# A change to a kernel

A Trainium2 kernel in raw Bass. Each change is traced through the code before it is run; then its result is given, and at the end why.

## The inputs

From the reference program:

~~~python
kernel_name = 'mk_seq_postln_d1_jaxref_r4_a4bc7a'
~~~

The reference program's inputs, by name, type and shape:

~~~text
L0_attn_x: float32 [8, 2048, 256]
L0_attn_W_in: float32 [256, 1024]
L0_attn_conv_w: float32 [512, 1, 4]
L0_attn_conv_b: float32 [512]
L0_attn_W_xproj: float32 [512, 33]
L0_attn_A_log: float32 [512, 16]
L0_attn_D: float32 [512]
L0_attn_W_out: float32 [512, 256]
L0_ffn_w_gate: float32 [704, 256]
L0_ffn_w_up: float32 [704, 256]
L0_ffn_w_down: float32 [256, 704]
~~~

## The kernel

This version passes the check below. Parts that the changes do not touch are left out, as marked.

~~~python
from contextlib import ExitStack
import concourse.bass as bass
from concourse import mybir
ALU = mybir.AluOpType
ACT = mybir.ActivationFunctionType
AX_X = mybir.AxisListType.X
F32 = mybir.dt.float32
F32R = mybir.dt.float32r
BF16 = mybir.dt.bfloat16
I32 = mybir.dt.int32
P = 128
TPS = 4
ST = TPS * P
EPS = 1e-5
QB = 16
TWO22 = 4194304.0
TIE = 1.0 - 2.0 ** -24
HALF_STEP = 1.5 * TWO22
NO_SIGN = 0x7FFFFFFF
def at_least(eng, sem, value):
    if isinstance(value, int) and value <= 0:
        return
    eng.wait_ge(sem, value)
def capped(value, top):
    return min(value, top) if isinstance(value, int) else value
def block_kernel(nc, x, W_in, conv_w, conv_b, W_xproj, D_skip, W_out, w_gate, w_up, w_down, out):
    B, L, DM = x.shape
    DI = W_in.shape[1] // 2
    NS = (W_xproj.shape[1] - 1) // 2
    NX = W_xproj.shape[1]
    KC = conv_w.shape[2]
    FF = w_gate.shape[0]
    KM = DM // P
    NB = DI // P
    SPS = L // ST
    NSUP = B * SPS
    NT = NSUP * TPS
    FC = FF // P
    FR = FF - FC * P
    H3 = 3 * NS
    QX = DM // QB
    QH = FF // QB
# ... lines 43 to 46 left out
    with ExitStack() as ctx:
        def sb(name, shape, dt=F32):
            return ctx.enter_context(nc.sbuf_tensor(name, shape, dt))
        def sem(name):
            return ctx.enter_context(nc.semaphore(name))
# ... lines 52 to 55 left out
        wd_hi = sb("wd_hi", [P, FC + 1, DM], F32R)
        wd_lo = sb("wd_lo", [P, FC + 1, DM], F32R)
        wout = sb("wout", [P, NB, DM])
        wxp = sb("wxp", [P, NB, NX])
# ... lines 60 to 62 left out
        ident = sb("ident", [P, P])
# ... lines 64 to 72 left out
        xps = sb("xps", [P, KC - 1 + ST])
        hist = sb("hist", [P, NB, KC - 1])
        acc = sb("acc", [P, ST])
        xcs = sb("xcs", [P, 2, ST])
# ... lines 77 to 94 left out
        xqT = sb("xqT", [P, 2 * KM, P], F32R)
# ... lines 96 to 98 left out
        hqT = sb("hqT", [P, 2 * (FC + 1), P], F32R)
# ... lines 100 to 106 left out
        pgu = ctx.enter_context(nc.psum_tensor("pgu", [P, 3 * 512], F32))
        pa = ctx.enter_context(nc.psum_tensor("pa", [P, 512], F32))
        pb = ctx.enter_context(nc.psum_tensor("pb", [P, 512], F32))
        pc = ctx.enter_context(nc.psum_tensor("pc", [P, 512], F32))
        pd = ctx.enter_context(nc.psum_tensor("pd", [P, 512], F32))
        pe_ = ctx.enter_context(nc.psum_tensor("pe_", [P, 512], F32))
# ... lines 113 to 126 left out
        xt_l = sem("xt_l")
        xp_pe = sem("xp_pe")
        xp_copied = sem("xp_copied")
        hist_set = sem("hist_set")
        tap_done = sem("tap_done")
        conv = sem("conv")
        xc_ready = sem("xc_ready")
        xc_saved = [sem("xc_saved0"), sem("xc_saved1")]
        xct_pe = sem("xct_pe")
        xct_copied = sem("xct_copied")
        ssm_pe = sem("ssm_pe")
        ssm_added = sem("ssm_added")
# ... lines 139 to 146 left out
        h_added = sem("h_added")
        h_link = sem("h_link")
        h_ready = sem("h_ready")
        ct_pe = sem("ct_pe")
        ct_ready = sem("ct_ready")
        y_pe = sem("y_pe")
        yd_done = sem("yd_done")
# ... lines 154 to 156 left out
        r_done = sem("r_done")
# ... lines 158 to 166 left out
        xq_pe = sem("xq_pe")
        xqT_hi = sem("xqT_hi")
# ... lines 169 to 176 left out
        hqT_hi = sem("hqT_hi")
        hqT_lo = sem("hqT_lo")
        dn_pe = sem("dn_pe")
# ... lines 180 to 187 left out
        NWEIGHTS = 11
        flat_sz = szr[:, :, :, :].rearrange("p a b c -> p (a b c)")
        flat_xc = xcr[:, :, :, :].rearrange("p a b c -> p (a b c)")
        GW = (FC + 1) * DM
# ... lines 192 to 199 left out
        def blocks(ap):
            return ap.rearrange("p (n k) -> p n k", k=QB)
        def spread(ap):
            return ap.unsqueeze(2).broadcast_to([P, ap.shape[1], QB])
# ... lines 204 to 218 left out
        def wait_apart(eng, *waits):
            waits = [(sm, v if isinstance(v, int) else eng.to_reg(v)) for sm, v in waits
                     if not (isinstance(v, int) and v <= 0)]
            eng.wait_ge(id_ready, 2)
            for sm, v in waits:
                eng.wait_ge(sm, v)
        def exists(number, top=NT):
            return not isinstance(number, int) or 0 <= number < top
        def ring_place(s, j):
            if j > 0:
                return j - 1, s
            return NB - 1, ((s + SPS - 1) % SPS if isinstance(s, int) else s - 1)
        def late_y(j, s):
            return j == 0 and isinstance(s, int) and s == 0
        def tail_here(j, s, sg):
            return exists(sg - 1, NSUP) and j == (0 if late_y(0, s) else 1)
        block = ctx.enter_context(nc.Block())
        @block.sync
        def _(q):
            q.dma_start(raw_in.rearrange("p (k n) -> p k n", k=KM),
                        W_in.rearrange("(k p) n -> p k n", p=P)).then_inc(w_landed, 16)
            for raw, w in ((raw_g, w_gate), (raw_u, w_up)):
                v = raw.rearrange("p (c k) -> p c k", c=FC + 1)
                q.dma_start(v[:, 0:FC, :], w[0:FC * P, :].rearrange("(c p) k -> p c k", p=P))\
                    .then_inc(w_landed, 16)
                q.dma_start(v[0:FR, FC, :], w[FC * P:FF, :]).then_inc(w_landed, 16)
            q.dma_start(raw_d.rearrange("p (m k) -> p m k", m=KM),
                        w_down.rearrange("(m p) k -> p m k", p=P)).then_inc(w_landed, 16)
            q.dma_start(wout[:, :, :], W_out.rearrange("(c p) n -> p c n", p=P)).then_inc(w_landed, 16)
            q.dma_start(wxp[:, :, :], W_xproj.rearrange("(c p) n -> p c n", p=P)).then_inc(w_landed, 16)
            q.dma_start(cw[:, :, :], conv_w.rearrange("(c p) a k -> p c (a k)", p=P)).then_inc(w_landed, 16)
            with nc.allow_non_contiguous_dma(reason="512 values, once"):
# ... lines 251 to 253 left out
            def body(i, sg, b, s):
                for j in range(TPS):
                    u, w = 4 * sg + j, 4 * i + j
                    v, to, tz = u - 1, w - 4, w - 8
                    if exists(to + 1):
                        at_least(q, r_done, to)
                        q.dma_start(xres[:, (j + 1) % 2, :], xtile[to + 1])\
                            .then_inc(xres_landed[(j + 1) % 2], 16)
                    if j == 1 and exists(sg, NSUP) and not (isinstance(sg, int) and sg == NSUP - 1):
                        q.wait_ge(xt_pe, 2 * sg + 2)
                        q.dma_start(xin[:, :, :], xf[sg + 1]).then_inc(xin_landed, 16)
                    if exists(v):
                        jb, sb_ = ring_place(s, j)
                        wait_apart(q, (xc_ready, v + 1), (yd_done, w))
                        q.dma_start(xcr[:, jb, sb_, :], xcs[:, jb % 2, :]).then_inc(xc_saved[jb % 2], 16)
                    if exists(tz):
                        q.wait_ge(out_ready, tz + 1)
                        q.dma_start(of[tz], outb[:, j % 2, :]).then_inc(out_saved[j % 2], 16)
            walk(body, q.Fori, last=2)
            for k in range(2):
                q.wait_ge(out_saved[k], 16 * (NT // 2))
        @block.gpsimd
        def _(pool):
            pool.memset(ident[:, :], 0.0).then_inc(id_zero, 1)
            pool.wait_ge(id_zero, 1)
            pool.affine_select(out=ident[:, :], in_=ident[:, :], compare_op=ALU.not_equal, fill=1.0,
# ... lines 280 to 286 left out
            def gate(i, j, s, w):
                pool.wait_ge(yd_done, w + 1)
                pool.wait_ge(z_ready, w + 1)
                pool.tensor_tensor(g[:, s % 2, j, :], g[:, s % 2, j, :], szr[:, j, s, :], ALU.mult)\
                    .then_inc(g_ready, 1)
            def body(i, sg, b, s):
                for j in range(TPS):
                    u, w = 4 * sg + j, 4 * i + j
                    v, to, tx, tg, td, tz = u - 1, w - 4, w - 5, w - 6, w - 7, w - 8
                    p1, p2 = exists(sg, NSUP), exists(i, NSUP)
                    if p2 and not late_y(j, s):
                        gate(i, j, s, w)
                    if exists(tx):
                        pool.wait_ge(xq_link, 6 * tx + 6)
                        at_least(pool, xq_pe, tx)
                        pool.tensor_tensor(blocks(xqs[:, :]), blocks(xnq[:, :]), spread(qsx[:, 1, :]),
                                           ALU.mult).then_inc(xprod_done, 1)
                    if j == 0 and exists(v):
                        st = sg - 1
                        wait_apart(pool, (ssm_added, 4 * st + 4), (ct_pe, st))
                        c_in = ssm[:, :, 1 + NS:NX]
                        c2 = ccat[:, :, :].rearrange("p t (a n) -> p t a n", a=3)
                        pool.tensor_copy(c2[:, :, 0, :].bitcast(F32R), c_in)
                        pool.tensor_copy(c2[:, :, 2, :].bitcast(F32R), c_in).then_inc(cc_hi, 1)
                        pool.wait_ge(cc_hi, st + 1)
                        pool.tensor_tensor(c2[:, :, 1, :].bitcast(F32R), c_in, c2[:, :, 0, :], ALU.subtract)\
                            .then_inc(cc_ready, 1)
                    if exists(to):
                        wait_apart(pool, (mv1_done, to + 1), (r1_ready, to))
                        pool.tensor_scalar(rs1[:, :], mv1[:, 1:2], EPS, None, ALU.add).then_inc(rs1_eps, 1)
                        pool.wait_ge(rs1_eps, to + 1)
                        pool.tensor_tensor(rs1[:, :], rs1[:, :], nhalf[:, :], ALU.pow).then_inc(rs1_done, 1)
                        wait_apart(pool, (rs1_done, to + 1))
                        pool.tensor_scalar(nm1[:, :], mv1[:, 0:1], rs1[:, :], -1.0, ALU.mult, ALU.mult)\
                            .then_inc(nm1_done, 1)
                    if p1:
                        wait_apart(pool, (conv, 3 * u))
                        if isinstance(s, int) and s == 0:
                            pool.memset(xps[:, 0:KC - 1], 0.0).then_inc(hist_set, 1)
                        else:
                            pool.tensor_copy(xps[:, 0:KC - 1], hist[:, j, :]).then_inc(hist_set, 1)
                        wait_apart(pool, (hist_set, u + 1), (xp_copied, u + 1), (xc_ready, u))
                        pool.tensor_copy(hist[:, j, :], xps[:, ST:ST + KC - 1])
                        pool.tensor_scalar(acc[:, :], xps[:, KC - 1:KC - 1 + ST], cw[:, j, KC - 1:KC],
                                           cb[:, j:j + 1], ALU.mult, ALU.add).then_inc(tap_done, 1)
                    if exists(tg):
                        pool.wait_ge(hq_link, 6 * tg + 6)
                        pool.tensor_tensor(blocks(hbuf[:, FF:2 * FF]), blocks(hnq[:, :]),
                                           spread(qsh[:, 1, :]), ALU.mult).then_inc(hprod_done, 1)
                    if exists(td):
                        wait_apart(pool, (mv2_done, td + 1), (out_ready, td))
                        pool.tensor_scalar(rs2[:, :], mv2[:, 1:2], EPS, None, ALU.add).then_inc(rs2_eps, 1)
                        pool.wait_ge(rs2_eps, td + 1)
                        pool.tensor_tensor(rs2[:, :], rs2[:, :], nhalf[:, :], ALU.pow).then_inc(rs2_done, 1)
                        wait_apart(pool, (rs2_done, td + 1))
                        pool.tensor_scalar(nm2[:, :], mv2[:, 0:1], rs2[:, :], -1.0, ALU.mult, ALU.mult)\
                            .then_inc(nm2_done, 1)
                    if p2 and late_y(j, s):
                        gate(i, j, s, w)
            walk(body, pool.Fori)
        def weight_groups():
            groups = []
            for n, base in ((0, 0), (1, FF)):
                for k in range(KM):
                    rows = [(c, P if c < FC else FR) for c in range(FC + 1)]
                    for part in (rows[0:4], rows[4:]):
                        pieces = [(quant_w[n][0:m, c * DM + k * P:c * DM + (k + 1) * P], m)
                                  for c, m in part]
                        width = sum(m for _, m in part)
                        lo = base + part[0][0] * P
                        groups.append((P, pieces, wgu_hi[:, k, lo:lo + width], wgu_lo[:, k, lo:lo + width]))
            for c in range(FC + 1):
                m = P if c < FC else FR
                pieces = [(quant_w[2][:, h * FF + c * P:h * FF + c * P + m], P) for h in range(KM)]
                groups.append((m, pieces, wd_hi[0:m, c, :], wd_lo[0:m, c, :]))
            return groups
        W_GROUPS = weight_groups()
        W_NEEDS = [1] * 4 + [2] * 4 + [3] * (FC + 1)
        @block.tensor
        def _(pe):
            pe.wait_ge(id_ready, 2)
            for n, (rows, pieces, _, _) in enumerate(W_GROUPS):
                bank = (pa, pb)[n % 2]
                pe.wait_ge(wq_ready, W_NEEDS[n])
                at_least(pe, wt_lo, n - 1)
                at = 0
                for src, m in pieces:
                    mm = pe.transpose(bank[0:rows, at:at + m], src, ident[0:src.shape[0], 0:src.shape[0]])
                    at += m
                mm.then_inc(wt_pe, 1)
            pe.wait_ge(wt_lo, len(W_GROUPS))
            pe.wait_ge(win_l, 1)
            pe.wait_ge(w_landed, 16 * NWEIGHTS)
            def split_product(bank, n, pairs):
                for m, (lhsT, rhs) in enumerate(pairs):
                    mm = pe.matmul(bank, lhsT, rhs, start=(m == 0), stop=(m == len(pairs) - 1))
                return mm
            def y_product(j, s, b, i, w, ssm_before):
                wait_apart(pe, (h_ready, b + 1), (ct_ready, i + 1), (yd_done, w), (ssm_added, ssm_before))
                pe.matmul(pc[:, :], hcat[:, j * P:(j + 1) * P], ctr[:, s, :], start=True, stop=True)\
                    .then_inc(y_pe, 1)
            def projection(bank, cols):
                return split_product(bank, ST, [(win_hi[:, k, cols], xt_hi[:, k, :]) for k in range(KM)]
                                     + [(win_hi[:, k, cols], xt_lo[:, k, :]) for k in range(KM)]
                                     + [(win_lo[:, k, cols], xt_hi[:, k, :]) for k in range(KM)])
            def z_product(j, s, u, sg):
                at_least(pe, z_ready, u)
                if j == 0:
                    pe.wait_ge(xt_l, 2 * sg + 2)
                projection(pb[:, :], slice(DI + j * P, DI + (j + 1) * P)).then_inc(z_pe, 1)
            def partial_state(sg, y_before, xp_before, xct_before):
                pe.wait_ge(dB_ready, sg)
                pe.wait_ge(xct_copied, 4 * sg)
                pe.wait_ge(ssm_added, 4 * sg)
                at_least(pe, yd_done, y_before)
                for t in range(TPS):
                    mm = pe.matmul(pc[0:H3, :], dB[:, t, :], xct[:, t, :],
                                   start=(t == 0), stop=(t == TPS - 1))
                mm.then_inc(h_pe, 1)
                wait_apart(pe, (cc_ready, sg), (xp_copied, xp_before), (xct_copied, xct_before))
                for t in range(TPS):
                    mm = pe.transpose(pa[0:H3, t * P:(t + 1) * P], ccat[:, t, :], ident[:, :])
                mm.then_inc(ct_pe, 1)
            def output_projection(i, j, s, to, td):
                pe.wait_ge(g_ready, 4 * i)
                at_least(pe, hqT_hi, 2 * td + 2)
                at_least(pe, hqT_lo, 2 * td + 2)
                at_least(pe, r_done, to)
                for c in range(NB):
                    mm = pe.matmul(pd[:, 0:DM], g[:, (s + 1) % 2, c, j * P:(j + 1) * P],
                                   wout[:, c, :], start=(c == 0), stop=(c == NB - 1))
                mm.then_inc(o_pe, 1)
            def transposed_x(td, tx):
                pe.wait_ge(xprod_done, tx + 1)
                at_least(pe, hqT_hi, 2 * td + 1)
                at_least(pe, hqT_lo, 2 * td + 1)
                at_least(pe, xqT_lo, tx)
                for c in range(KM):
                    mm = pe.transpose(pe_[:, c * P:(c + 1) * P], xqs[:, c * P:(c + 1) * P], ident[:, :])
                mm.then_inc(xq_pe, 1)
            def body(i, sg, b, s):
                for j in range(TPS):
                    u, w = 4 * sg + j, 4 * i + j
                    v, to, tx, tg, td, tz = u - 1, w - 4, w - 5, w - 6, w - 7, w - 8
                    p1, p2 = exists(sg, NSUP), exists(i, NSUP)
                    jb = (j - 1) % NB
                    if j == 0 and p1:
                        pe.wait_ge(xin_landed, 16 * (sg + 1))
                        at_least(pe, xp_copied, u)
                        at_least(pe, z_ready, u)
                        for k in range(KM):
                            for t in range(TPS):
                                mm = pe.transpose((pa, pb)[k][:, t * P:(t + 1) * P],
                                                  xin[:, t, k * P:(k + 1) * P], ident[:, :])
                            mm.then_inc(xt_pe, 1)
                    if p2 and not late_y(j, s):
                        y_product(j, s, b, i, w, capped(v, NT))
                    if exists(tg):
                        pe.wait_ge(xqT_hi, tg + 1)
                        pe.wait_ge(xqT_lo, tg + 1)
                        at_least(pe, h_done, tg)
                        for lo in range(0, 2 * FF, 512):
                            hi_ = min(lo + 512, 2 * FF)
                            pairs = [(xqT[:, k, :], wgu_hi[:, k, lo:hi_]) for k in range(KM)] \
                                + [(xqT[:, k, :], wgu_lo[:, k, lo:hi_]) for k in range(KM)] \
                                + [(xqT[:, KM + k, :], wgu_hi[:, k, lo:hi_]) for k in range(KM)]
                            mm = split_product(pgu[:, lo:hi_], hi_ - lo, pairs)
                        mm.then_inc(gu_pe, 1)
                    if exists(td):
                        pe.wait_ge(hprod_done, td + 1)
                        at_least(pe, xqT_hi, capped(tx, NT))
                        at_least(pe, xqT_lo, capped(tx, NT))
                        for n in range(4):
                            mm = pe.transpose(pe_[:, n * P:(n + 1) * P],
                                              hbuf[:, FF + n * P:FF + (n + 1) * P], ident[:, :])
                        mm.then_inc(hq_pe, 1)
                        at_least(pe, r_done, capped(to, NT))
                        at_least(pe, r2_done, td)
                        for n in range(4, FC + 1):
                            mm = pe.transpose(pd[:, (n - 4) * P:(n - 3) * P],
                                              hbuf[:, FF + n * P:FF + (n + 1) * P], ident[:, :])
                        mm.then_inc(hq_pe, 1)
                    if not late_y(j, s) and p1:
                        z_product(j, s, u, sg)
                    if j == 1 and exists(to):
                        output_projection(i, j, s, to, td)
                    if j == 1 and exists(tx):
                        transposed_x(td, tx)
                    if j == 1 and tail_here(j, s, sg):
                        partial_state(sg, w + 1, u, v)
                    if exists(v):
                        pe.wait_ge(xc_ready, v + 1)
                        if j == 1:
                            at_least(pe, ct_ready, sg)
                        pe.wait_ge(xp_copied, v + 1)
                        if j == 0 and p1:
                            pe.wait_ge(xt_l, 2 * sg + 1)
                        for t in range(TPS):
                            mm = pe.transpose(pa[:, t * P:(t + 1) * P], xcs[:, jb % 2, t * P:(t + 1) * P],
                                              ident[:, :])
                        mm.then_inc(xct_pe, 1)
                        at_least(pe, yd_done, w if late_y(j, s) else w + 1)
                        at_least(pe, ssm_added, v)
                        if j == 1:
                            at_least(pe, h_added, sg)
                        for t in range(TPS):
                            mm = pe.matmul(pc[:, t * NX:(t + 1) * NX], xcs[:, jb % 2, t * P:(t + 1) * P],
                                           wxp[:, jb, :], start=True, stop=True)
                        mm.then_inc(ssm_pe, 1)
                    if j != 1 and exists(tx):
                        transposed_x(td, tx)
                    if j != 1 and exists(to):
                        output_projection(i, j, s, to, td)
                    if p1:
                        if j == 0:
                            pe.wait_ge(xt_l, 2 * sg + 2)
                        at_least(pe, xct_copied, u)
                        projection(pa[:, :], slice(j * P, (j + 1) * P)).then_inc(xp_pe, 1)
                    if exists(td):
                        pe.wait_ge(hqT_hi, 2 * td + 2)
                        pe.wait_ge(hqT_lo, 2 * td + 2)
                        pe.wait_ge(r_done, capped(to + 1, NT))
                        pairs = []
                        for c in range(FC + 1):
                            m_ = P if c < FC else FR
                            pairs += [(hqT[0:m_, c, :], wd_hi[0:m_, c, :]),
                                      (hqT[0:m_, c, :], wd_lo[0:m_, c, :]),
                                      (hqT[0:m_, FC + 1 + c, :], wd_hi[0:m_, c, :])]
                        split_product(pd[:, 0:DM], DM, pairs).then_inc(dn_pe, 1)
                    if j == 0 and tail_here(j, s, sg):
                        partial_state(sg, w, u + 1 if p1 else u, u)
                    if p2 and late_y(j, s):
                        y_product(j, s, b, i, w, u)
                    if late_y(j, s) and p1:
                        z_product(j, s, u, sg)
            walk(body, pe.Fori)
        @block.scalar
        def _(act):
            act.wait_ge(w_landed, 16 * NWEIGHTS)
            act.activation(win_hi[:, :, :].rearrange("p k n -> p (k n)"), raw_in, ACT.Copy).then_inc(win_h, 1)
            for n, (rows, pieces, hi, _) in enumerate(W_GROUPS):
                act.wait_ge(wt_pe, n + 1)
                act.activation(hi, (pa, pb)[n % 2][0:rows, 0:hi.shape[1]], ACT.Copy).then_inc(wt_hi, 1)
            def silu_table():
                act.activation(warm[:, :], ident[:, 0:1], ACT.Silu)
            def silu_z(i, j, s, u, w):
                act.wait_ge(z_pe, u + 1)
                if exists(i, NSUP):
                    act.wait_ge(g_ready, w + 1)
                act.activation(szr[:, j, s, :], pb[:, :], ACT.Silu).then_inc(z_ready, 1)
            def xc_copy(j, jb, v):
                act.wait_ge(xct_pe, v + 1)
                act.activation(xct[:, :, jb * P:(jb + 1) * P],
                               pa[:, :].rearrange("p (t n) -> p t n", t=TPS), ACT.Copy)\
                    .then_inc(xct_copied, 1)
            def c_copy(j, s, sg):
                act.wait_ge(ct_pe, sg)
                act.activation(ctr[:, ring_place(s, 0)[1], :], pa[0:H3, :], ACT.Copy).then_inc(ct_ready, 1)
            def softplus(sg):
                st = sg - 1
                act.wait_ge(ssm_added, 4 * st + 4)
                at_least(act, d_ready, st)
                act.activation(sp[:, 0, :], ssm[:, :, 0], ACT.Abs).then_inc(sp_link, 1)
                act.wait_ge(sp_link, 3 * st + 1)
                act.activation(sp[:, 1, :], sp[:, 0, :], ACT.Exp, scale=-1.0).then_inc(sp_link, 1)
                act.wait_ge(sp_link, 3 * st + 2)
                act.activation(sp[:, 2, :], sp[:, 1, :], ACT.Ln, bias=1.0).then_inc(sp_link, 1)
            def body(i, sg, b, s):
                for j in range(TPS):
                    u, w = 4 * sg + j, 4 * i + j
                    v, to, tx, tg, td, tz = u - 1, w - 4, w - 5, w - 6, w - 7, w - 8
                    p1 = exists(sg, NSUP)
                    jb = (j - 1) % NB
                    if j == 0 and p1:
                        for k in range(KM):
                            act.wait_ge(xt_pe, 2 * sg + k + 1)
                            act.activation(xt_hi[:, k, :], (pa, pb)[k][:, :], ACT.Copy).then_inc(xt_h, 1)
                    if exists(td):
                        act.wait_ge(hq_pe, 2 * td + 1)
                        act.activation(hqT[:, 0:4, :], pe_[:, :].rearrange("p (c n) -> p c n", c=4), ACT.Copy)\
                            .then_inc(hqT_hi, 1)
                        act.wait_ge(hq_pe, 2 * td + 2)
                        act.activation(hqT[:, 4:6, :], pd[:, 0:2 * P].rearrange("p (c n) -> p c n", c=2),
                                       ACT.Copy).then_inc(hqT_hi, 1)
                    if exists(tg):
                        act.wait_ge(gu_pe, tg + 1)
                        at_least(act, hq_link, 6 * tg)
                        act.activation(hbuf[:, 0:FF], pgu[:, 0:FF], ACT.Silu).then_inc(sg_ready, 1)
                    if exists(tx):
                        act.wait_ge(xq_link, 6 * tx + 4)
                        act.activation(xbig[:, :], xv[:, :], ACT.Abs, scale=TWO22).then_inc(xbig_ready, 1)
                    if exists(v):
                        act.wait_ge(conv, 3 * v + 3)
                        at_least(act, ssm_pe, v - 1)
                        at_least(act, xc_saved[jb % 2], 16 * (2 * (sg - (1 if j == 0 else 0)) + jb // 2))
                        act.activation(xcs[:, jb % 2, :], acc[:, :], ACT.Silu).then_inc(xc_ready, 1)
                    if exists(tz):
                        act.wait_ge(nm2_done, tz + 1)
                        at_least(act, out_saved[j % 2], 16 * (2 * i + j // 2 - 4))
                        act.activation(outb[:, j % 2, :], r2[:, :], ACT.Identity, bias=nm2[:, :],
                                       scale=rs2[:, :]).then_inc(out_ready, 1)
                    if j != 1 and exists(v):
                        xc_copy(j, jb, v)
                    if exists(tx):
                        act.wait_ge(xq_pe, tx + 1)
                        act.activation(xqT[:, 0:KM, :], pe_[:, 0:DM].rearrange("p (c n) -> p c n", c=KM), ACT.Copy)\
                            .then_inc(xqT_hi, 1)
                    if j == 0 and exists(v) and late_y(j, s):
                        softplus(sg)
                    if not late_y(j, s) and p1:
                        silu_z(i, j, s, u, w)
                    if exists(tg):
                        act.wait_ge(hq_link, 6 * tg + 4)
                        act.activation(hbuf[:, 0:FF], hbuf[:, FF:2 * FF], ACT.Abs, scale=TWO22)\
                            .then_inc(hbig_ready, 1)
                    if j == 1 and tail_here(j, s, sg):
                        c_copy(j, s, sg)
                    if j == 1 and exists(v):
                        xc_copy(j, jb, v)
                    if p1:
                        act.wait_ge(xp_pe, u + 1)
                        at_least(act, conv, 3 * u)
                        at_least(act, tap_done, u)
                        act.activation(xps[:, KC - 1:KC - 1 + ST], pa[:, :], ACT.Copy).then_inc(xp_copied, 1)
                    if j == 0 and tail_here(j, s, sg):
                        c_copy(j, s, sg)
                    if late_y(j, s) and p1:
                        silu_z(i, j, s, u, w)
                    if exists(to):
                        act.wait_ge(nm1_done, to + 1)
                        act.activation(r1[:, j, :], r1[:, j, :], ACT.Identity, bias=nm1[:, :], scale=rs1[:, :])\
                            .then_inc(r1_ready, 1)
                    if j == 0 and exists(v) and not late_y(j, s):
                        softplus(sg)
                        silu_table()
            walk(body, act.Fori)
        @block.vector
        def _(dve):
            def q_absmax(src, small):
                return dve.tensor_reduce(small[0], blocks(src), AX_X, ALU.max, apply_absolute_value=True)
            def q_scale(small):
                return dve.tensor_scalar(small[1], small[0], 1.0 / 6.0, 1e-12, ALU.mult, ALU.max)
            def q_inverse(small):
                return dve.reciprocal(small[2], small[1])
            def q_divide(src, small, v):
                return dve.scalar_tensor_tensor(blocks(v), blocks(src), -TIE, spread(small[2]),
                                                ALU.mult, ALU.mult)
            def q_add(v, big):
                return dve.scalar_tensor_tensor(v, big, HALF_STEP, v, ALU.max, ALU.add)
            def q_take(v, big, q):
                return dve.scalar_tensor_tensor(q, big, HALF_STEP, v, ALU.max, ALU.subtract)
            dve.memset(raw_g[FR:P, FC * DM:GW], 0.0)
            dve.memset(raw_u[FR:P, FC * DM:GW], 0.0).then_inc(w_zero, 1)
            dve.memset(hacc[:, :], 0.0).then_inc(w_zero, 1)
            dve.memset(hbuf[:, 2 * FF:FF + (FC + 1) * P], 0.0).then_inc(w_zero, 1)
            dve.wait_ge(w_landed, 16 * NWEIGHTS)
            dve.wait_ge(w_zero, 3)
            count = [0]
            def wlink(ins):
                count[0] += 1
                ins.then_inc(wq_link, 1)
                dve.wait_ge(wq_link, count[0])
# ... lines 649 to 668 left out
            def y_skip(i, j, s, w):
                dve.wait_ge(y_pe, w + 1)
                dve.wait_ge(xc_saved[j % 2], 16 * (2 * i + j // 2 + 1))
                at_least(dve, o_pe, 4 * i - 4)
                dve.scalar_tensor_tensor(g[:, s % 2, j, :], xcr[:, j, s, :], dsk[:, j:j + 1], pc[:, :],
                                         ALU.mult, ALU.add).then_inc(yd_done, 1)
            def delta_b(sg):
                st = sg - 1
                dve.wait_ge(sp_link, 3 * st + 3)
                dve.scalar_tensor_tensor(delta[:, :], ssm[:, :, 0], 0.0, sp[:, 2, :],
                                         ALU.max, ALU.add).then_inc(d_ready, 1)
                dve.wait_ge(d_ready, st + 1)
                at_least(dve, h_pe, st)
                dve.tensor_tensor(
                    dB[:, :, :].rearrange("p t (a n) -> p t a n", a=3),
                    ssm[:, :, 1:1 + NS].unsqueeze(2).broadcast_to([P, TPS, 3, NS]),
                    delta[:, :].unsqueeze(2).unsqueeze(3).broadcast_to([P, TPS, 3, NS]),
                    ALU.mult).then_inc(dB_ready, 1)
            def add_state(sg, s, b):
                st = sg - 1
                dve.wait_ge(h_pe, st + 1)
                at_least(dve, h_added, st)
                dve.tensor_tensor(hacc[:, :], hacc[:, :], pc[0:H3, :], ALU.add).then_inc(h_added, 1)
                if isinstance(s, int) and s == 0:
                    dve.wait_ge(h_added, st + 1)
                    dve.tensor_scalar(hcat[:, :], hacc[:, :], 1.0 / L, None, ALU.mult)\
                        .then_inc(h_link, 1)
                    dve.wait_ge(h_link, 2 * b + 1)
                    dve.scalar_tensor_tensor(hcat[2 * NS:H3, :], hacc[2 * NS:H3, :], 1.0 / L,
                                             hcat[2 * NS:H3, :], ALU.mult, ALU.subtract)\
                        .then_inc(h_link, 1)
                    dve.wait_ge(h_link, 2 * b + 2)
                    dve.memset(hacc[:, :], 0.0).then_inc(h_ready, 1)
                    dve.wait_ge(h_ready, b + 1)
            def add_projection(j, v, sg):
                dve.wait_ge(ssm_pe, v + 1)
                view = pc[:, 0:TPS * NX].rearrange("p (t n) -> p t n", t=TPS)
                if j == 1:
                    at_least(dve, dB_ready, sg)
                    at_least(dve, cc_ready, sg)
                    dve.tensor_copy(ssm[:, :, :], view).then_inc(ssm_added, 1)
                else:
                    dve.wait_ge(ssm_added, v)
                    dve.tensor_tensor(ssm[:, :, :], ssm[:, :, :], view, ALU.add).then_inc(ssm_added, 1)
            def body(i, sg, b, s):
                for j in range(TPS):
# ... lines 715 to 719 left out
                    def tap(k):
                        if not exists(v):
                            return
                        if k == 0:
                            dve.wait_ge(tap_done, v + 1)
                        else:
                            dve.wait_ge(conv, 3 * v + k)
                        dve.scalar_tensor_tensor(acc[:, :], xps[:, k:k + ST], cw[:, jb, k:k + 1], acc[:, :],
                                                 ALU.mult, ALU.add).then_inc(conv, 1)
                    if j == 0 and p1:
                        for k in range(KM):
                            dve.wait_ge(xt_h, 2 * sg + k + 1)
                            dve.tensor_tensor(xt_lo[:, k, :], (pa, pb)[k][:, :], xt_hi[:, k, :],
                                              ALU.subtract).then_inc(xt_l, 1)
                    if p2 and not late_y(j, s):
                        y_skip(i, j, s, w)
# ... lines 736 to 750 left out
                    if exists(td):
                        dve.wait_ge(hqT_hi, 2 * td + 1)
                        dve.tensor_tensor(hqT[:, FC + 1:FC + 5, :], pe_[:, :].rearrange("p (c n) -> p c n", c=4),
                                          hqT[:, 0:4, :], ALU.subtract).then_inc(hqT_lo, 1)
                        dve.wait_ge(hqT_hi, 2 * td + 2)
                        dve.tensor_tensor(hqT[:, FC + 5:FC + 7, :],
                                          pd[:, 0:2 * P].rearrange("p (c n) -> p c n", c=2),
                                          hqT[:, 4:6, :], ALU.subtract).then_inc(hqT_lo, 1)
                    if exists(tx):
                        dve.wait_ge(xbig_ready, tx + 1)
                        q_add(xv[:, :], xbig[:, :]).then_inc(xq_link, 1)
                        dve.wait_ge(xq_link, 6 * tx + 5)
                        q_take(xv[:, :], xbig[:, :], xnq[:, :]).then_inc(xq_link, 1)
                    if j == 1 and tail_here(j, s, sg):
                        delta_b(sg)
                    if exists(tg):
# ... lines 767 to 769 left out
                    if j != 1 and exists(v):
                        add_projection(j, v, sg)
                    if exists(tg):
                        dve.wait_ge(h_done, tg + 1)
                        q_absmax(h, small_h).then_inc(hq_link, 1)
                    if exists(to):
                        dve.wait_ge(o_pe, to + 1)
                        dve.wait_ge(xres_landed[j % 2], 16 * (2 * i + j // 2 - 1))
                        dve.tensor_tensor(r1[:, j, :], pd[:, 0:DM], xres[:, j % 2, :], ALU.add)\
                            .then_inc(r_done, 1)
                    if exists(tg):
                        at_least(dve, hprod_done, tg)
                        dve.wait_ge(hq_link, 6 * tg + 1)
                        q_scale(small_h).then_inc(hq_link, 1)
                    if exists(to):
                        wait_apart(dve, (r_done, to + 1))
                        dve.bn_stats(st1[:, :], r1[:, j, :]).then_inc(st1_done, 1)
                    if exists(tg):
                        dve.wait_ge(hq_link, 6 * tg + 2)
                        q_inverse(small_h).then_inc(hq_link, 1)
                    if exists(to):
                        wait_apart(dve, (st1_done, to + 1), (r1_ready, to))
                        dve.bn_aggr(mv1[:, :], st1[:, :]).then_inc(mv1_done, 1)
                    if exists(tg):
                        dve.wait_ge(hq_link, 6 * tg + 3)
                        q_divide(h, small_h, h).then_inc(hq_link, 1)
                    if exists(tx):
                        dve.wait_ge(xqT_hi, tx + 1)
                        dve.tensor_tensor(xqT[:, KM:2 * KM, :], pe_[:, 0:DM].rearrange("p (c n) -> p c n", c=KM),
                                          xqT[:, 0:KM, :], ALU.subtract).then_inc(xqT_lo, 1)
                    if exists(tg):
                        dve.wait_ge(hbig_ready, tg + 1)
                        q_add(h, hbuf[:, 0:FF]).then_inc(hq_link, 1)
                        dve.wait_ge(hq_link, 6 * tg + 5)
                        q_take(h, hbuf[:, 0:FF], hnq[:, :]).then_inc(hq_link, 1)
                    if j == 1 and tail_here(j, s, sg):
                        add_state(sg, s, b)
                    if j == 1 and exists(v):
                        add_projection(j, v, sg)
                    if j == 0 and tail_here(j, s, sg):
                        delta_b(sg)
                    if exists(td):
                        dve.wait_ge(dn_pe, td + 1)
                        at_least(dve, out_ready, td)
                        dve.tensor_tensor(r2[:, :], pd[:, 0:DM], r1[:, (j - 3) % TPS, :], ALU.add)\
                            .then_inc(r2_done, 1)
                        dve.wait_ge(r2_done, td + 1)
                        dve.bn_stats(st2[:, :], r2[:, :]).then_inc(st2_done, 1)
                        wait_apart(dve, (st2_done, td + 1))
                        dve.bn_aggr(mv2[:, :], st2[:, :]).then_inc(mv2_done, 1)
                    if j == 0 and tail_here(j, s, sg):
                        add_state(sg, s, b)
                    if p2 and late_y(j, s):
                        y_skip(i, j, s, w)
            walk(body, dve.Fori)
_INS = ['L0_attn_x', 'L0_attn_W_in', 'L0_attn_conv_w', 'L0_attn_conv_b', 'L0_attn_W_xproj', 'L0_attn_D',
        'L0_attn_W_out', 'L0_ffn_w_gate', 'L0_ffn_w_up', 'L0_ffn_w_down']
def kernel(**inputs):
    import numpy as _np
    import concourse.bacc as _bacc
    from concourse import mybir as _mybir
    from concourse.bass_utils import run_bass_kernel_spmd as _run
    nc = _bacc.Bacc("TRN2", target_bir_lowering=False, num_devices=1)
    arrays, args = {}, []
    for name in _INS:
        a = _np.ascontiguousarray(inputs[name])
        arrays[f"in_{name}_dram"] = a
        args.append(nc.dram_tensor(f"in_{name}_dram", a.shape, _mybir.dt.from_np(a.dtype), kind="ExternalInput").ap())
    shape = inputs['L0_attn_x'].shape
    args.append(nc.dram_tensor("out_0_dram", shape, _mybir.dt.float32, kind="ExternalOutput").ap())
# ... lines 840 to 843 left out
~~~

## The check

Each version is built for the chip and then run in the instruction-level simulator with its race detector on. The run must end, and the outputs must be finite and agree with the reference within bounds. A version can fail by a data race, a semaphore race, a deadlock, NaN or inf, wrong values, a read of memory that it has not written, or a refusal by the build. The simulator fills memory that was never written with NaN and refuses most reads of bytes that still belong to an earlier tile.

## Change 1, to the kernel above

~~~diff
--- before.py
+++ after.py
@@ -394,7 +394,7 @@
                 if j == 0:
                     pe.wait_ge(xt_l, 2 * sg + 2)
                 projection(pb[:, :], slice(DI + j * P, DI + (j + 1) * P)).then_inc(z_pe, 1)
-            def partial_state(sg, y_before, xp_before, xct_before):
+            def partial_state(sg, y_before):
                 pe.wait_ge(dB_ready, sg)
                 pe.wait_ge(xct_copied, 4 * sg)
                 pe.wait_ge(ssm_added, 4 * sg)
@@ -403,6 +403,7 @@
                     mm = pe.matmul(pc[0:H3, :], dB[:, t, :], xct[:, t, :],
                                    start=(t == 0), stop=(t == TPS - 1))
                 mm.then_inc(h_pe, 1)
+            def transposed_c(sg, xp_before, xct_before):
                 wait_apart(pe, (cc_ready, sg), (xp_copied, xp_before), (xct_copied, xct_before))
                 for t in range(TPS):
                     mm = pe.transpose(pa[0:H3, t * P:(t + 1) * P], ccat[:, t, :], ident[:, :])
@@ -424,6 +425,37 @@
                 for c in range(KM):
                     mm = pe.transpose(pe_[:, c * P:(c + 1) * P], xqs[:, c * P:(c + 1) * P], ident[:, :])
                 mm.then_inc(xq_pe, 1)
+            def transposed_conv(j, jb, sg, u, v, p1):
+                pe.wait_ge(xc_ready, v + 1)
+                if p1:
+                    pe.wait_ge(xp_copied, u + 1)
+                if j == 1:
+                    at_least(pe, ct_ready, sg)
+                for t in range(TPS):
+                    mm = pe.transpose(pa[:, t * P:(t + 1) * P], xcs[:, jb % 2, t * P:(t + 1) * P],
+                                      ident[:, :])
+                mm.then_inc(xct_pe, 1)
+            def state_projection(j, jb, s, sg, v, w):
+                pe.wait_ge(xc_ready, v + 1)
+                at_least(pe, yd_done, w if late_y(j, s) else w + 1)
+                at_least(pe, ssm_added, v)
+                if j == 1:
+                    at_least(pe, h_added, sg)
+                for t in range(TPS):
+                    mm = pe.matmul(pc[:, t * NX:(t + 1) * NX], xcs[:, jb % 2, t * P:(t + 1) * P],
+                                   wxp[:, jb, :], start=True, stop=True)
+                mm.then_inc(ssm_pe, 1)
+            def down_projection(to, td):
+                pe.wait_ge(hqT_hi, 2 * td + 2)
+                pe.wait_ge(hqT_lo, 2 * td + 2)
+                pe.wait_ge(r_done, capped(to + 1, NT))
+                pairs = []
+                for c in range(FC + 1):
+                    m_ = P if c < FC else FR
+                    pairs += [(hqT[0:m_, c, :], wd_hi[0:m_, c, :]),
+                              (hqT[0:m_, c, :], wd_lo[0:m_, c, :]),
+                              (hqT[0:m_, FC + 1 + c, :], wd_hi[0:m_, c, :])]
+                split_product(pd[:, 0:DM], DM, pairs).then_inc(dn_pe, 1)
             def body(i, sg, b, s):
                 for j in range(TPS):
                     u, w = 4 * sg + j, 4 * i + j
@@ -432,7 +464,7 @@
                     jb = (j - 1) % NB
                     if j == 0 and p1:
                         pe.wait_ge(xin_landed, 16 * (sg + 1))
-                        at_least(pe, xp_copied, u)
+                        at_least(pe, xct_copied, v)
                         at_least(pe, z_ready, u)
                         for k in range(KM):
                             for t in range(TPS):
@@ -466,55 +498,36 @@
                             mm = pe.transpose(pd[:, (n - 4) * P:(n - 3) * P],
                                               hbuf[:, FF + n * P:FF + (n + 1) * P], ident[:, :])
                         mm.then_inc(hq_pe, 1)
-                    if not late_y(j, s) and p1:
-                        z_product(j, s, u, sg)
-                    if j == 1 and exists(to):
-                        output_projection(i, j, s, to, td)
-                    if j == 1 and exists(tx):
-                        transposed_x(td, tx)
-                    if j == 1 and tail_here(j, s, sg):
-                        partial_state(sg, w + 1, u, v)
-                    if exists(v):
-                        pe.wait_ge(xc_ready, v + 1)
-                        if j == 1:
-                            at_least(pe, ct_ready, sg)
-                        pe.wait_ge(xp_copied, v + 1)
-                        if j == 0 and p1:
-                            pe.wait_ge(xt_l, 2 * sg + 1)
-                        for t in range(TPS):
-                            mm = pe.transpose(pa[:, t * P:(t + 1) * P], xcs[:, jb % 2, t * P:(t + 1) * P],
-                                              ident[:, :])
-                        mm.then_inc(xct_pe, 1)
-                        at_least(pe, yd_done, w if late_y(j, s) else w + 1)
-                        at_least(pe, ssm_added, v)
-                        if j == 1:
-                            at_least(pe, h_added, sg)
-                        for t in range(TPS):
-                            mm = pe.matmul(pc[:, t * NX:(t + 1) * NX], xcs[:, jb % 2, t * P:(t + 1) * P],
-                                           wxp[:, jb, :], start=True, stop=True)
-                        mm.then_inc(ssm_pe, 1)
-                    if j != 1 and exists(tx):
-                        transposed_x(td, tx)
-                    if j != 1 and exists(to):
-                        output_projection(i, j, s, to, td)
                     if p1:
                         if j == 0:
                             pe.wait_ge(xt_l, 2 * sg + 2)
-                        at_least(pe, xct_copied, u)
+                        at_least(pe, xct_copied, v)
+                        at_least(pe, xp_copied, u)
+                        if j == 1 and late_y(0, s):
+                            at_least(pe, ct_ready, sg)
                         projection(pa[:, :], slice(j * P, (j + 1) * P)).then_inc(xp_pe, 1)
+                    if not late_y(j, s) and p1:
+                        z_product(j, s, u, sg)
+                    if j != 1 and exists(v):
+                        state_projection(j, jb, s, sg, v, w)
+                    if exists(tx):
+                        transposed_x(td, tx)
+                    if exists(to):
+                        output_projection(i, j, s, to, td)
+                    if j == 1 and tail_here(j, s, sg):
+                        partial_state(sg, w + 1)
+                    if j != 1 and exists(v):
+                        transposed_conv(j, jb, sg, u, v, p1)
                     if exists(td):
-                        pe.wait_ge(hqT_hi, 2 * td + 2)
-                        pe.wait_ge(hqT_lo, 2 * td + 2)
-                        pe.wait_ge(r_done, capped(to + 1, NT))
-                        pairs = []
-                        for c in range(FC + 1):
-                            m_ = P if c < FC else FR
-                            pairs += [(hqT[0:m_, c, :], wd_hi[0:m_, c, :]),
-                                      (hqT[0:m_, c, :], wd_lo[0:m_, c, :]),
-                                      (hqT[0:m_, FC + 1 + c, :], wd_hi[0:m_, c, :])]
-                        split_product(pd[:, 0:DM], DM, pairs).then_inc(dn_pe, 1)
+                        down_projection(to, td)
+                    if j == 1 and tail_here(j, s, sg):
+                        transposed_c(sg, u + 1, v)
+                    if j == 1 and exists(v):
+                        transposed_conv(j, jb, sg, u, v, p1)
+                        state_projection(j, jb, s, sg, v, w)
                     if j == 0 and tail_here(j, s, sg):
-                        partial_state(sg, w, u + 1 if p1 else u, u)
+                        partial_state(sg, w)
+                        transposed_c(sg, u + 1 if p1 else u, u)
                     if p2 and late_y(j, s):
                         y_product(j, s, b, i, w, u)
                     if late_y(j, s) and p1:
@@ -580,6 +593,17 @@
                         at_least(act, ssm_pe, v - 1)
                         at_least(act, xc_saved[jb % 2], 16 * (2 * (sg - (1 if j == 0 else 0)) + jb // 2))
                         act.activation(xcs[:, jb % 2, :], acc[:, :], ACT.Silu).then_inc(xc_ready, 1)
+                    if p1:
+                        act.wait_ge(xp_pe, u + 1)
+                        at_least(act, conv, 3 * u)
+                        at_least(act, tap_done, u)
+                        act.activation(xps[:, KC - 1:KC - 1 + ST], pa[:, :], ACT.Copy).then_inc(xp_copied, 1)
+                    if not late_y(j, s) and p1:
+                        silu_z(i, j, s, u, w)
+                    if exists(tx):
+                        act.wait_ge(xq_pe, tx + 1)
+                        act.activation(xqT[:, 0:KM, :], pe_[:, 0:DM].rearrange("p (c n) -> p c n", c=KM), ACT.Copy)\
+                            .then_inc(xqT_hi, 1)
                     if exists(tz):
                         act.wait_ge(nm2_done, tz + 1)
                         at_least(act, out_saved[j % 2], 16 * (2 * i + j // 2 - 4))
@@ -587,14 +611,8 @@
                                        scale=rs2[:, :]).then_inc(out_ready, 1)
                     if j != 1 and exists(v):
                         xc_copy(j, jb, v)
-                    if exists(tx):
-                        act.wait_ge(xq_pe, tx + 1)
-                        act.activation(xqT[:, 0:KM, :], pe_[:, 0:DM].rearrange("p (c n) -> p c n", c=KM), ACT.Copy)\
-                            .then_inc(xqT_hi, 1)
                     if j == 0 and exists(v) and late_y(j, s):
                         softplus(sg)
-                    if not late_y(j, s) and p1:
-                        silu_z(i, j, s, u, w)
                     if exists(tg):
                         act.wait_ge(hq_link, 6 * tg + 4)
                         act.activation(hbuf[:, 0:FF], hbuf[:, FF:2 * FF], ACT.Abs, scale=TWO22)\
@@ -603,11 +621,6 @@
                         c_copy(j, s, sg)
                     if j == 1 and exists(v):
                         xc_copy(j, jb, v)
-                    if p1:
-                        act.wait_ge(xp_pe, u + 1)
-                        at_least(act, conv, 3 * u)
-                        at_least(act, tap_done, u)
-                        act.activation(xps[:, KC - 1:KC - 1 + ST], pa[:, :], ACT.Copy).then_inc(xp_copied, 1)
                     if j == 0 and tail_here(j, s, sg):
                         c_copy(j, s, sg)
                     if late_y(j, s) and p1:
@@ -804,8 +817,6 @@
                         q_take(h, hbuf[:, 0:FF], hnq[:, :]).then_inc(hq_link, 1)
                     if j == 1 and tail_here(j, s, sg):
                         add_state(sg, s, b)
-                    if j == 1 and exists(v):
-                        add_projection(j, v, sg)
                     if j == 0 and tail_here(j, s, sg):
                         delta_b(sg)
                     if exists(td):
@@ -817,6 +828,8 @@
                         dve.bn_stats(st2[:, :], r2[:, :]).then_inc(st2_done, 1)
                         wait_apart(dve, (st2_done, td + 1))
                         dve.bn_aggr(mv2[:, :], st2[:, :]).then_inc(mv2_done, 1)
+                    if j == 1 and exists(v):
+                        add_projection(j, v, sg)
                     if j == 0 and tail_here(j, s, sg):
                         add_state(sg, s, b)
                     if p2 and late_y(j, s):
~~~

### Trace

1. The diff, in order.
 - `partial_state` loses its `pa` half, which becomes `transposed_c` (ccat to `pa`, `ct_pe`).
 - New helpers on TensorE: `transposed_conv` (xcs to `pa`, `xct_pe`), `state_projection` (xcs and wxp to `pc`, `ssm_pe`), `down_projection` (`pd`, `dn_pe`).
 - The x transposes wait `xct_copied >= v` instead of `xp_copied >= u`.
 - TensorE body: projection (`pa`) comes first, then z (`pb`), state projection, `transposed_x`, output projection, partial state, conv transposes, down projection. At j=1 the C transposes, conv transposes and state projection come last.
 - ScalarE: the `xps` copy, `silu_z` and the `xqT` copy move up behind the Silu into xcs.
 - VectorE: the j=1 `add_projection` moves behind the `mv2` block.

2. Bank `pa` at j=0, u=8 (sg=2), v=7. The last writers in step 7 were projection 7 and then `transposed_conv` for v=6. Does `xct_copied >= 7` cover both? The conv copy of v=6 makes the count 7, and its transpose had waited `xp_copied, u + 1` = 8. Both readers are covered. For `pb`, `at_least(pe, z_ready, u)` remains. At u=0 both waits fall away, and `wt_lo` for all groups came before.

3. Projection into `pa`, same step. x transposes are read by ScalarE (xt_hi) and VectorE (xt_lo). `pe.wait_ge(xt_l, 2 * sg + 2)` = 6 closes both, as VectorE waited on `xt_h`. For j=2, u=10, v=9: the latest use is `transposed_conv` of v=8, count 9; `xct_copied >= 9` matches. For j=1 after a late step, `transposed_c` ran last at j=0, and the new `at_least(pe, ct_ready, sg)` under `late_y(0, s)` covers it. In a non-late j=1, `transposed_c` comes after the projection.

4. `transposed_conv` after the projection: `xp_copied >= u + 1` is the copy of this very projection. At j=1 non-late, `transposed_c` lies between, itself behind `xp_copied u + 1` and `xct_copied v`; then `ct_ready >= sg` protects `pa` before the conv transposes. At j=0 late, `transposed_c` waits `xct_copied >= u`, the copy of v = u-1. These counts match.

5. The drain step u=NT, v=NT-1, p1 false. No projection runs, so no direct wait on `xct_copied >= v` precedes `transposed_conv`. Can it overwrite `pa` while ScalarE still copies v-1? It waits `xc_ready >= NT`, the Silu of step NT, which ScalarE issues after `xc_copy` of v-1 in step NT-1. The Trainium skill's PSUM page calls the ScalarE queue strict FIFO, and that increment fires on completion of the Silu, behind the copy. The projection of step NT-1 was copied before the preceding `transposed_conv`. This is the thinnest ordering; it holds by the ScalarE queue.

6. xcs reuse. `state_projection` now precedes `transposed_conv` for j != 1, so `at_least(act, ssm_pe, v - 1)` no longer implies that the conv transposes of v-2 have read the half. What does? ScalarE's own `xc_copy` for v-2 waited `xct_pe >= v - 1` in step u-2, before the Silu of v on the same queue. For v=9 that is `xct_pe >= 8`. Closed. The DMA read is still covered by `xc_saved`.

7. Bank `pc`. At j != 1: y, then state projection behind `yd_done` (w+1, or w when late) and `ssm_added >= v`. At j=1: y; partial state behind `ssm_added 4*sg` and `yd_done w + 1`; then state projection behind `h_added >= sg`. Late y waits `h_ready b+1` and `ssm_added u`. VectorE adds the state before the moved `add_projection`, in agreement with TensorE's order.

8. `xct`: j=1 `xc_copy` rewrites columns 0:P that partial state reads. It waits for `xct_pe` of a transpose issued after those matmuls, and the tensor page of the Trainium skill says matmuls complete in program order. Closed. `ctr` is written only behind `ct_pe`, later than the earlier y matmuls.

9. `xps`: the early copy keeps `conv >= 3*u` and `tap_done >= u`. The first covers all taps of v; the second covers Pool's read into hist and acc of step u-1. Closed. Pool's own acc write still waits `xc_ready u`.

10. Deadlock at j != 1. ScalarE waits in turn for `xp_pe u+1`, `z_pe u+1`, `xq_pe tx+1`, `nm2_done tz+1`, `xct_pe v+1`. TensorE gives projection, z, state projection (needs the Silu already issued), `transposed_x` (needs `xprod_done`, fed by `xbig`, which ScalarE issued earlier), output projection (`g_ready 4*i`, earlier steps), conv transposes (the copy already done). No wait points forward. `nm2_done tz+1` is Pool's work of the previous step. `silu_z` needs `g_ready w+1`; the gate needs only y of this step and an old z.

11. Deadlock at j=1. TensorE partial state needs `dB_ready sg`; `delta_b` on VectorE precedes its h work, and softplus was issued by ScalarE at j=0. Down projection needs `r_done to+1`, fed by output projection above. VectorE finishes `mv2` from `dn_pe`, then waits `ssm_pe`, which TensorE issues after down projection. ScalarE `hbig`, `c_copy`, `xc_copy` follow in that order, matching `ct_pe` before `xct_pe`. VectorE's `add_state` waits only `h_pe`, before down projection. No cycle.

12. Late j=0: TensorE ends with partial state and `transposed_c`. ScalarE softplus needs `ssm_added 4*sg`, given by VectorE's j=0 `add_projection` from the earlier state projection. `delta_b` then gives dB; `c_copy` comes after hbig. It closes. Pool's `cc_ready` needs the same `ssm_added`.

13. Other banks. `pe_`: hq transposes, then `transposed_x` behind `hqT_hi` and `hqT_lo` 2*td+1, unchanged. `pd`: hq behind `r2_done td`, output, down with `r_done to+1`. `xqT` is rewritten behind `xq_pe`, which follows the gate/up matmuls. `szr` keeps `g_ready w + 1`.

14. `walk`, and the VectorE lines that call the taps, are left out; the visible `conv` counts are unchanged. New operands are the old ones moved, so legality does not change.

15. Forecast: no fault follows. The riskiest new access is the conv transpose at u=NT without an `xct_copied` wait; `xc_ready >= v + 1` on the in-order ScalarE queue closes it. Next is xcs reuse, closed by ScalarE's own wait on `xct_pe`.

Verdict before the run: it passes the check (chance of passing: 84 in 100).

### Result

The version passed the check.

## Why change 1 passed

A near version failed with a data race:

~~~text
PsumBankConflict: PSUM bank conflict (core 0): PE WRITE(pa) and the earlier Activation READ(pa) both use PSUM bank 3, partitions 0-31, and nothing orders them: the earlier instruction is Activation instruction #109 and engine PE is only synchronized with Activation instructions through #108.
Prior Instruction I-8707 : ACT Activation wait:S[ct_pe]>=4 out=[dt.float32r@ctr_set+1536:[[2048, 48], [1, 512]]] in=[dt.float32@pa_set:[[512, 48], [1, 512]], 0, 1, 0] func=ActivationFunctionType.Copy  update:S[ct_ready]++1
[cut]
~~~

From that version to this one:

~~~diff
--- before.py
+++ after.py
@@ -504,4 +504,6 @@
                         at_least(pe, xct_copied, v)
                         at_least(pe, xp_copied, u)
+                        if j == 1 and late_y(0, s):
+                            at_least(pe, ct_ready, sg)
                         projection(pa[:, :], slice(j * P, (j + 1) * P)).then_inc(xp_pe, 1)
                     if not late_y(j, s) and p1:
~~~

The weak spot is the step after a late one, such as sg=4, j=1 (u=17, v=16). At the late j=0, TensorE ends its `pa` work with `transposed_c`, and ScalarE's `c_copy` reads `pa[0:H3, :]`. The moved projection is now the next writer of `pa`.

Its waits `xct_copied >= 16` and `xp_copied >= 17` are met by copies that ScalarE issues before `c_copy`, so neither shows that this read has ended. The added `at_least(pe, ct_ready, sg)`, with sg=4, does, because `c_copy` itself increments `ct_ready`.

The near version differs only by lacking that condition and wait. Its message names the read: `wait:S[ct_pe]>=4`, output in `ctr`, `update:S[ct_ready]++1`. Its offset 1536 is ring slot 3 of 512-wide slots, which fits s=0 with SPS=4. The writer is cut off; likely it is the j=1 projection.

In the old kernel the j=1 conv transposes waited for `ct_ready` before the projection.

The rule is in the message, and the PSUM page of the Trainium skill agrees: two engines on one bank and quadrant must be ordered, reads included. That such an unordered pair would collide on a chip is not run.

The trace in hindsight. The forecast was right. Step 3 decided it: it found that `transposed_c` runs last at a late j=0 and closed the projection with `ct_ready`, the line whose absence fails in the near version. It gave this no special weight; step 15 ranked the u=NT transposes first instead.

Step 11 is false in "`add_state` waits only `h_pe`": it also has `at_least(dve, h_added, st)`. VectorE's own earlier `add_state` meets that, so no cycle arises. Step 12 is false in "TensorE ends with partial state and `transposed_c`": the late `y_product` (`p2`) and `z_product` (`p1`) follow them, but they write `pc` and `pb`, so `transposed_c` is still the last writer of `pa` in that step.

The pass settles, for the checker, the doubts on the drain step (5), xcs reuse (6) and deadlock (10 to 12). Step 5's order on the ScalarE queue is not settled for the chip. Step 9's tap calls are in left-out lines, as step 14 states.

To carry over. When a matmul is moved ahead of another writer of the same PSUM bank, list the waits that stood before that other writer and check that every reader of the bank's last contents, on rare paths such as the late step too, is still awaited.
